# A change to a kernel

A Trainium2 kernel in raw Bass. Each change is traced through the code before it is run; then its result is given, and at the end why.

## The inputs

From the reference program:

~~~python
kernel_name = 'mk_xattn_ffn_d1_seqx_r2_35db0b'
~~~

The reference program's inputs, by name, type and shape:

~~~text
x: float32 [8, 1024, 512]
ctx_1024: float32 [8, 64, 512]
L0_xattn_ln_l_w: float32 [512]
L0_xattn_ln_l_b: float32 [512]
L0_xattn_ln_c_w: float32 [512]
L0_xattn_ln_c_b: float32 [512]
L0_xattn_Wq: float32 [512, 1024]
L0_xattn_Wkv: float32 [512, 2048]
L0_xattn_Wo: float32 [1024, 512]
L0_xattn_bo: float32 [512]
L0_ffn_clip_x: float32 [1]
L0_ffn_clip_down: float32 [1]
L0_ffn_w_gate: float32 [1408, 512]
L0_ffn_w_up: float32 [1408, 512]
L0_ffn_w_down: float32 [512, 1408]
~~~

## The kernel

This version passes the check below. Parts that the changes do not touch are left out, as marked.

~~~python
import numpy as np
import concourse.bass as bass
import concourse.mybir as mybir
from contextlib import ExitStack
fp32 = mybir.dt.float32
fp16 = mybir.dt.float16
bf16 = mybir.dt.bfloat16
i32 = mybir.dt.int32
ALU = mybir.AluOpType
ACT = mybir.ActivationFunctionType
AX = mybir.AxisListType
P = 128
NB, NTOK, D = 8, 1024, 512
SEQ, H, DH = 64, 16, 64
INNER = H * DH
FF = 1408
# ... lines 17 to 19 left out
DC = D // P
# ... lines 21 to 24 left out
NCTX = NB * SEQ
EPS = 1e-5
CLIP = 11.0
QMAX = 127.0
MAGIC = 1.5 * 2.0 ** 23
LN_GAIN = 2.0 ** 11
PROB_GAIN = 2.0 ** 14
OPER_TOP = 13
LN_REACH = float(np.sqrt(D)) * 1.0001
CTX_GAIN = 2.0 ** -9
WEIGHT_TOP = 10
KEY_GAIN = 2.0 ** -12
VALUE_GAIN = 2.0 ** -14
Q_BIAS_GAIN = 2.0 ** -18
RSQRT_OPS = 11
PSLOTS = 10
UNITS = FT + DC
SPLITS = ((0, 0), (0, 1), (1, 0))
def rsqrt(nc, dve, y, v, t, sem, base):
    k = [0]
    def done(ins):
        k[0] += 1
        ins.then_inc(sem, 1)
        dve.wait_ge(sem, base + k[0])
    done(nc.vector.tensor_scalar(y.bitcast(i32), v.bitcast(i32), 1, None, ALU.logical_shift_right))
    done(nc.vector.tensor_scalar(y.bitcast(i32), y.bitcast(i32), -1.0, float(0x5F3759DF), ALU.mult, ALU.add))
    for _ in range(3):
        done(nc.vector.tensor_tensor(t, v, y, ALU.mult))
        done(nc.vector.scalar_tensor_tensor(t, t, -0.5, y, ALU.mult, ALU.mult))
        done(nc.vector.scalar_tensor_tensor(y, t, 1.5, y, ALU.add, ALU.mult))
    assert k[0] == RSQRT_OPS
def split_products(nc, out, a_hi, a_lo, b_hi, b_lo, first, last):
    nc.tensor.matmul(out, a_hi, b_hi, start=first, stop=False)
    nc.tensor.matmul(out, a_hi, b_lo, start=False, stop=False)
    return nc.tensor.matmul(out, a_lo, b_hi, start=False, stop=last)
class Counter:
    def __init__(self, eng, sem):
        self.eng, self.sem, self.n = eng, sem, 0
    def __call__(self, ins):
        self.n += 1
        ins.then_inc(self.sem, 1)
        self.eng.wait_ge(self.sem, self.n)
class Kept:
    pass
def attention(nc, ctx, sem, keep, vectors, ctx_in, wq, wkv, wo, x_in, w_gate, w_up, w_down, kv_d, fold_d, x1_d, gate_up_q, down_q):
    sb = lambda n, s, d: ctx.enter_context(nc.sbuf_tensor(n, s, d))
    M = sb("M", [P, 2, DC, KT, P], fp16)
    kvb = sb("kvb", [P, 2, 2, IC, SEQ], fp16)
    cT = sb("cT", [P, 2, DC, NCTX], fp16)
    y = sb("y", [P, 2, D], fp32)
    y16 = sb("y16", [P, 2, 2, D], fp16)
    yT = sb("yT", [P, 2, 2, DC, GT], fp16)
    x = sb("x", [P, 4, TT, D], fp32)
    E = sb("E", [P, 2, KT, GT], fp32)
    p16 = sb("p16", [P, PSLOTS, 2, GT], fp16)
    VW = sb("VW", [P, 2, KT, D], fp16)
    esum = sb("esum", [P, GT], fp32)
    rtok = sb("rtok", [P, TT, H], fp32)
    rexp = sb("rexp", [P, TT, H, KS], fp32)
    stage = E[:, 1].rearrange("p t n -> p (t n)").bitcast(fp16).rearrange("p (k a q n) -> p k a q n", k=4, a=2, q=2)
    st = sb("st", [P, TT, 6], fp32)
    mv = sb("mv", [P, 2, TT, 2], fp32)
    rv = sb("rv", [P, 2, TT], fp32)
    rs = sb("rs", [P, 2, TT], fp32)
    rt = sb("rt", [P, 2, TT], fp32)
    st1 = sb("st1", [P, TT, 6], fp32)
    raw = sb("ffn_raw", [P, FF], fp32)
    quant = sb("ffn_quant", [P, FF], bf16)
    inv = sb("ffn_row_inv", [P, 2], fp32)
    magic = keep.magic
    cx, cf = E[:, 0, 0:TT], E[:, 0, TT:KT]
    wide = lambda half: half.rearrange("p (c n) -> p c n", c=DC)
    wk32 = wide(M[:, :, :, :, :].rearrange("p a c t u -> p (a c t u)").bitcast(fp32))
    wq32 = wide(x[:, 2:4].rearrange("p g t d -> p (g t d)"))
    wv32, wo32 = wide(E[:, 1].rearrange("p t n -> p (t n)")), E[:, 1]
    halves16 = lambda flat: flat.rearrange("p (a c n) -> p a c n", a=2, c=DC)
    parts16 = lambda flat: flat.rearrange("p (b a c s) -> p b a c s", b=NB, a=2, c=IC)
    vw_flat = VW[:, :, :, :].rearrange("p a t n -> p (a t n)")
    p_flat = p16[:, :, :, :].rearrange("p k a n -> p (k a n)")[:, 0:2 * DC * INNER]
    w16 = [halves16(vw_flat), halves16(E[:, 0].rearrange("p t n -> p (t n)").bitcast(fp16))]
# ... lines 105 to 111 stand in the diff
    cxs = sb("cx_stats", [P, TT, 6], fp32)
    cmv = sb("cx_mean_var", [P, TT, 2], fp32)
    cr = sb("cx_rstd", [P, 3, TT], fp32)
    cols = sb("vector_cols", [P, 4, DC], fp32)
    ones = sb("ones_row", [P, P], fp32)
    amax = sb("amax", [P, 8], fp32)
    reach = sb("amax_all", [P, 8], fp32)
    SL, SB, SC, WK, WQ, WV, WO = 0, 1, 2, 4, 5, 6, 7
    sc = sb("operand_scales", [P, 2, 8], fp32)
    ccol = sb("context_cols", [P, 2, DC], fp32)
    mcol = sb("key_cols", [P, DC], fp32)
    qb = sb("q_bias", [P, IC], fp32)
    tmp = sb("scale_tmp", [P, 4], fp32)
    warm = sb("table_warm", [P, 1], fp32)
    squares = sb("weight_squares", [P, 4, DC], fp32)
    misc = ctx.enter_context(nc.psum_tensor("misc", [P, 512], fp32))
    ring = [ctx.enter_context(nc.psum_tensor(f"ring{i}", [P, 512], fp32)) for i in range(4)]
    po = [ctx.enter_context(nc.psum_tensor(f"po{i}", [P, 512], fp32)) for i in range(2)]
    pd = ctx.enter_context(nc.psum_tensor("pd", [P, 512], fp32))
    x_loaded = [sem(f"x_loaded{i}") for i in range(4)]
    x1_stored = [sem(f"x1_stored{i}") for i in range(4)]
    keys_loaded, values_loaded, kv_stored = sem("keys_loaded"), sem("values_loaded"), sem("kv_stored")
    made, ld_vec, ld_c, ld_w, ld_misc = sem("made_by_pool"), sem("ld_vec"), sem("ld_c"), [[sem(f"ld_w{k}_{c}") for c in range(DC)] for k in range(4)], sem("ld_misc")
    const_turned, step, sig = sem("const_turned"), sem("open_step"), sem("clip_exp")
    c_centred, c_turned, c_full, c_lo = sem("c_centred"), sem("c_turned"), sem("c_full"), sem("c_lo")
    w_hi, w_lo = [sem("wk_hi"), sem("wv_hi")], [sem("wk_lo"), sem("wv_lo")]
    kv_ready, kv_hi, kv_lo = [sem("k_ready"), sem("v_ready")], [sem("k_hi"), sem("v_hi16")], [sem("k_lo"), sem("v_lo16")]
    q_turned, q_hi, q_lo = sem("q_turned"), sem("q_hi"), sem("q_lo")
    o_hi, o_lo = sem("wo_hi"), sem("wo_lo")
    squared, summed = [sem(f"squared{k}") for k in range(4)], sem("summed")
    spread_in, spread_out, scales = sem("spread_in"), sem("spread_out"), sem("scales")
    qb_ready, qb_split = sem("qb_ready"), sem("qb_split")
    bias_all, biases = sem("bias_all"), sem("biases")
    out_known = sem("out_known")
    fold_spilled, fold_loaded = [sem(f"fold_spilled{k}") for k in range(4)], sem("fold_loaded")
    ln_step, ln_y, y_hi, y_lo = sem("ln_step"), sem("ln_y"), sem("y_hi"), sem("y_lo")
    y_turned = [sem("y_turned0"), sem("y_turned1")]
    scores, capped, floored, exps, sums = sem("scores"), sem("capped"), sem("floored"), sem("exps"), sem("sums")
    dens, rdens, rden_turned = sem("dens"), sem("rdens"), sem("rden_turned")
    prob, prob_hi, prob_lo = sem("prob"), sem("prob_hi"), sem("prob_lo")
    x_biased, x_scaled = sem("x_biased"), sem("x_scaled")
    outs, outs_taken, x1_step, x1_seen = sem("outs"), sem("outs_taken"), sem("x1_step"), sem("x1_seen")
    m_psum, m_hi, m_lo = sem("m_psum"), sem("m_hi"), sem("m_lo")
    v_psum, v_hi, v_lo = sem("v_psum"), sem("v_hi"), sem("v_lo")
    magic_set, f_loaded, f_step, f_known = sem("magic_set"), sem("f_loaded"), sem("f_step"), sem("f_known")
    f_scaled, f_rounded, f_spilled = sem("f_scaled"), sem("f_rounded"), sem("f_spilled")
    keep.done = dict(magic_set=magic_set, scores=scores, m_psum=m_psum, v_psum=v_psum, f_spilled=f_spilled, x1_stored=x1_stored, x1_seen=x1_seen)
    xg = x_in.rearrange("b (j t p) d -> (b j) p t d", j=2, p=P)
    M2 = M[:, :, :, :, :].rearrange("p a c t (w u) -> p a c t w u", w=2)
    fold_units = fold_d.rearrange("a q r t n -> a (q r t) n").rearrange("a (h k p) n -> a k p h n", h=2, p=P)
    last_p16 = yT[:, :, :, :, :].rearrange("p j a c n -> p (j a c n)").rearrange("p (t a n) -> p t a n", t=KT, a=2)
    unit_tiles = lambda u: (2 * u, 2 * u + 1) if u < FT else ()
    unit_size = lambda u: 2 * D if u < FT else FF
    fold_operand = lambda b, kind: kv16[kind][:, 0] if b == 0 else kvb[:, kind]
    scaled_before = lambda u: 2 * min(u, FT) + max(u - FT, 0)
    def probs(g, a, t):
        return last_p16[:, t, a] if g == NG - 1 else p16[:, (KT * g + t) % PSLOTS, a]
    norm_slot = lambda g: g if g < 2 else 0
    def value_product(b, u):
        return po[u % 2] if b == 0 else ring[u % 4]
    STEPS = NG + 1
    def wait(eng, s, v):
        if v > 0:
            eng.wait_ge(s, v)
    def keys_folded_in(s):
        return (s - 1) // 2 + 1 if s >= 1 and s % 2 == 1 and s + 1 < NG else None
    def values_folded_in(s):
        return s // 2 if s % 2 == 0 and s < NG else None
    def highs_beside(s, t):
        if s == 1:
            return ((), (), (0,), (1,), (2, 3), (4,), (5,), (6, 7))[t]
        return (t + 2,) if s > 1 and t < 6 else ()
    def row_beside(s, t):
        return t // 2 if t % 2 == 1 and s + 1 < NG and (s > 1 or t >= 5) else None
    FOLD_AFTER = ((0, 1, 2, 3), (4, 5, 6, 7), (), ())
    def half_of(kind, a, n):
        return kv16[kind][:, :, a, n, :]
    def pair_product(n):
        return po[n % 2][:].rearrange("p (b s) -> p b s", b=NB)
    def on_sync(sp):
# ... lines 192 to 202 left out
        def load_opening():
            for k, v in enumerate(vectors[0:4]):
                sp.dma_start(vec_rows[DC * k:DC * k + DC, :], v.rearrange("(c p) -> c p", p=P)).then_inc(ld_vec, 16)
# ... lines 206 to 242 left out
        def load_unit(u):
# ... lines 244 to 247 left out
            if u < FT:
                for k, n in enumerate(unit_tiles(u)):
                    src = (w_gate, w_up)[n // FT].rearrange("(t p) d -> t p d", p=P)[n % FT]
                    sp.dma_start(raw[:, k * D:(k + 1) * D], src).then_inc(f_loaded, 16)
            else:
                sp.dma_start(raw[:], w_down.rearrange("(c p) i -> c p i", p=P)[u - FT]).then_inc(f_loaded, 16)
# ... lines 254 to 304 left out
    def on_gpsimd(pool):
        do = Counter(pool, made)
        do(nc.gpsimd.memset(keep.ident32[:], 0.0))
        do(nc.gpsimd.affine_select(out=keep.ident32[:], in_=keep.ident32[:], compare_op=ALU.not_equal, fill=1.0,
                                   base=0, pattern=[[-1, P]], channel_multiplier=1))
        do(nc.gpsimd.memset(keep.head_rows[:], 1.0))
        do(nc.gpsimd.affine_select(out=keep.head_rows[:], in_=keep.head_rows[:], compare_op=ALU.is_ge, fill=0.0,
                                   base=0, pattern=[[1, P]], channel_multiplier=-KS))
        do(nc.gpsimd.affine_select(out=keep.head_rows[:], in_=keep.head_rows[:], compare_op=ALU.is_ge, fill=0.0,
                                   base=KS - 1, pattern=[[-1, P]], channel_multiplier=KS))
        nc.gpsimd.memset(magic[:, 0:1], MAGIC).then_inc(magic_set, 1)
        nc.gpsimd.memset(magic[:, 1:2], -MAGIC).then_inc(magic_set, 1)
        def bias(g, t):
            pool.wait_ge(ln_y, 4 * g + t + 1)
            nc.gpsimd.tensor_tensor(x[:, g % 4, t], x[:, g % 4, t], keep.bo[:], ALU.add).then_inc(x_biased, 1)
        def add_up(g, t):
            pool.wait_ge(exps, 8 * g + t + 1)
            if t == 1:
                wait(pool, dens, g)
                nc.gpsimd.tensor_tensor(esum[:], E[:, g % 2, 0], E[:, g % 2, 1], ALU.add).then_inc(sums, 1)
            else:
                pool.wait_ge(sums, 7 * g + t - 1)
                nc.gpsimd.tensor_tensor(esum[:], esum[:], E[:, g % 2, t], ALU.add).then_inc(sums, 1)
# ... lines 328 to 341 left out
    def on_scalar(act):
# ... lines 343 to 392 left out
        def scale_unit(u):
            act.wait_ge(f_known, u + 1)
            for k in range(2) if u < FT else range(1):
                part = slice(k * D, (k + 1) * D) if u < FT else slice(0, FF)
                nc.scalar.activation(raw[:, part], raw[:, part], ACT.Identity, scale=inv[:, k:k + 1], bias=magic[:, 0:1]).then_inc(f_scaled, 1)
# ... lines 398 to 402 left out
        def weight_high(kind, c):
# ... lines 404 to 407 left out
            nc.scalar.activation(w16[kind][:, 0, c], (wk32, wv32)[kind][:, c], ACT.Copy,
                                 scale=sc[:, 0, (WK, WV)[kind]:(WK, WV)[kind] + 1]).then_inc(w_hi[kind], 1)
# ... lines 410 to 412 left out
        def q_high(n):
# ... lines 414 to 416 left out
            nc.scalar.activation(keep.wqT16[:, 0, n, :], ring[n % 4][:], ACT.Copy, scale=sc[:, 0, WQ:WQ + 1]).then_inc(q_hi, 1)
        def wo_high(k):
            if k == 0:
                act.wait_ge(scales, 5)
            nc.scalar.activation(keep.wo16[:, 0, 2 * k:2 * k + 2], wo32[:, 2 * k:2 * k + 2], ACT.Copy, scale=sc[:, 0, WO:WO + 1]).then_inc(o_hi, 1)
# ... lines 422 to 503 left out
    def on_vector(dve):
# ... lines 505 to 509 left out
                nc.vector.bn_stats(st[:, t, :], x[:, g % 4, t, :]).then_inc(ln_step, 1)
            ln.n += TT
        def norm_aggregates(g):
            dve.wait_ge(ln_step, ln.n)
            for t in range(TT):
                nc.vector.bn_aggr(mv[:, norm_slot(g), t, :], st[:, t, :]).then_inc(ln_step, 1)
            ln.n += TT
        def norm_rstd(first, last):
            part = slice(norm_slot(first), norm_slot(last) + 1)
            dve.wait_ge(ln_step, ln.n)
            ln(nc.vector.tensor_scalar(rv[:, part], mv[:, part, :, 1], 1.0 + EPS, EPS * EPS, ALU.mult, ALU.add))
            rsqrt(nc, dve, rs[:, part], rv[:, part], rt[:, part], ln_step, ln.n)
            ln.n += RSQRT_OPS
            ln(nc.vector.tensor_scalar(rs[:, part], rs[:, part], LN_GAIN, None, ALU.mult))
        def norm_rows(g, t):
            wait(dve, y_lo, 4 * g + t - 1)
            j = norm_slot(g)
            nc.vector.tensor_scalar(y[:, t % 2], x[:, g % 4, t], mv[:, j, t, 0:1], rs[:, j, t:t + 1], ALU.subtract, ALU.mult).then_inc(ln_y, 1)
        def low_y(g, t):
            dve.wait_ge(y_hi, 4 * g + t + 1)
            nc.vector.tensor_tensor(y16[:, t % 2, 1], y[:, t % 2], y16[:, t % 2, 0], ALU.subtract).then_inc(y_lo, 1)
        def fold_key(b, u):
            dve.wait_ge(m_hi, 8 * b + u + 1)
            nc.vector.scalar_tensor_tensor(M2[:, 1, u // 2, :, u % 2, :], ring[u % 4][:].rearrange("p (t u) -> p t u", t=KT),
                                           mcol[:, u // 2:u // 2 + 1], M2[:, 0, u // 2, :, u % 2, :], ALU.mult, ALU.subtract).then_inc(m_lo, 1)
        def fold_value(b, q):
            dve.wait_ge(v_hi, 8 * b + q + 1)
            nc.vector.scalar_tensor_tensor(stage[:, q // 2, 1, q % 2], value_product(b, q)[:], VALUE_GAIN, stage[:, q // 2, 0, q % 2],
                                           ALU.mult, ALU.subtract).then_inc(v_lo, 1)
        def fold(s, u):
            if keys_folded_in(s) is not None:
                fold_key(keys_folded_in(s), u)
            elif values_folded_in(s) is not None:
                fold_value(values_folded_in(s), u)
        def invert(g):
            dve.wait_ge(dens, g + 1)
            nc.vector.reciprocal(rtok[:].rearrange("p t h -> p (t h)"), pd[:, 0:TT * H]).then_inc(rdens, 1)
            dve.wait_ge(rdens, 2 * g + 1)
            nc.vector.tensor_copy(rexp[:], rtok[:].rearrange("p t (h a) -> p t h a", a=1).broadcast_to((P, TT, H, KS))).then_inc(rdens, 1)
        def divide(g, t):
            if t == 0:
                dve.wait_ge(rden_turned, g + 1)
            dve.wait_ge(exps, 8 * g + t + 1)
            nc.vector.tensor_tensor(E[:, g % 2, t], E[:, g % 2, t], pd[:], ALU.mult).then_inc(prob, 1)
        def low(g, t):
            dve.wait_ge(prob_hi, 8 * g + t + 1)
            nc.vector.tensor_tensor(probs(g, 1, t), E[:, g % 2, t], probs(g, 0, t), ALU.subtract).then_inc(prob_lo, 1)
        def take(g, t):
            if t == 0:
                dve.wait_ge(x_scaled, g + 1)
            dve.wait_ge(outs, 4 * g + t + 1)
            xt, row = x[:, g % 4, t], keep.rows[:, TT * g + t]
            nc.vector.tensor_tensor_reduce(xt, po[t % 2][:], xt, keep.out_scale[:], -3e38,
                                           ALU.add, ALU.max, row[:, 2:3]).then_inc(outs_taken, 1)
            dve.wait_ge(outs_taken, 4 * g + t + 1)
            nc.vector.bn_stats(st1[:, t, :], xt).then_inc(x1_step, 1)
            nc.vector.tensor_reduce(row[:, 3:4], xt, AX.X, ALU.min)
            dve.wait_ge(x1_step, 4 * g + t + 1)
            ins = nc.vector.bn_aggr(row[:, 0:2], st1[:, t, :])
            if t == TT - 1:
                ins.then_inc(x1_seen, 1)
        def unit_range(u):
            dve.wait_ge(f_loaded, 16 * (2 * min(u + 1, FT) + max(u + 1 - FT, 0)))
            if u < FT:
                scale = keep.row_scale[:, :, :].rearrange("p w t -> p (w t)")[:, 2 * u:2 * u + 2]
                src = raw[:, 0:2 * D].rearrange("p (t d) -> p t d", t=2)
            else:
                scale, src = keep.down_scale[:, u - FT:u - FT + 1], raw[:]
            n = 2 if u < FT else 1
            nc.vector.tensor_reduce(scale, src, AX.X, ALU.max, apply_absolute_value=True).then_inc(f_step, 1)
            dve.wait_ge(f_step, 2 * u + 1)
            nc.vector.tensor_scalar(scale, scale, 1.0 / QMAX, None, ALU.mult).then_inc(f_step, 1)
            dve.wait_ge(f_step, 2 * u + 2)
            wait(dve, f_scaled, scaled_before(u))
            nc.vector.reciprocal(inv[:, 0:n], scale).then_inc(f_known, 1)
        def round_unit(u):
            n = unit_size(u)
            dve.wait_ge(f_scaled, scaled_before(u + 1))
            wait(dve, f_spilled, 16 * u)
            nc.vector.tensor_scalar(quant[:, 0:n], raw[:, 0:n], MAGIC, QMAX, ALU.subtract, ALU.min).then_inc(f_rounded, 1)
# ... lines 590 to 599 stand in the diff
            do(nc.vector.tensor_scalar(top.bitcast(i32), top.bitcast(i32), 1, 0x7F800000, ALU.logical_shift_right, ALU.bitwise_and))
            do(nc.vector.reciprocal(sc[:, 0, k:k + 1], top))
            do(nc.vector.tensor_scalar(sc[:, 1, k:k + 1], top, 2.0 ** (64 - WEIGHT_TOP), None, ALU.mult))
            nc.vector.tensor_scalar(sc[:, 0, k:k + 1], sc[:, 0, k:k + 1], 2.0 ** (WEIGHT_TOP - 64), None, ALU.mult).then_inc(scales, 1)
            dve.wait_ge(scales, count)
        def scale_by_sum(k, sums, done, count):
            dve.wait_ge(summed, done)
            do(nc.vector.tensor_reduce(reach[:, k:k + 1], sums, AX.X, ALU.add))
            weight_scale(k, count)
        def rows_seen(k, slot):
            dve.wait_ge(squared[k - WK], DC)
            do(nc.vector.tensor_reduce(amax[:, k:k + 1], squares[:, k - WK], AX.X, ALU.max))
            nc.vector.tensor_scalar(diag[:, slot], keep.ident32[:], amax[:, k:k + 1], None, ALU.mult).then_inc(spread_in, 1)
        def scale_by_rows(k, spread, done, count):
            dve.wait_ge(spread_out, done)
            do(nc.vector.tensor_reduce(reach[:, k:k + 1], spread, AX.X, ALU.max))
            weight_scale(k, count)
        def weight_low(kind, c):
            k = (WK, WV)[kind]
            dve.wait_ge(w_hi[kind], c + 1)
            nc.vector.scalar_tensor_tensor(w16[kind][:, 1, c], (wk32, wv32)[kind][:, c], sc[:, 0, k:k + 1], w16[kind][:, 0, c],
                                           ALU.mult, ALU.subtract).then_inc(w_lo[kind], 1)
        def kv_low(kind, n):
            dve.wait_ge(kv_hi[kind], n + 1)
            nc.vector.tensor_tensor(half_of(kind, 1, n), pair_product(n), half_of(kind, 0, n), ALU.subtract).then_inc(kv_lo[kind], 1)
        def q_low(n):
            dve.wait_ge(q_hi, n + 1)
            nc.vector.scalar_tensor_tensor(keep.wqT16[:, 1, n, :], ring[n % 4][:], sc[:, 0, WQ:WQ + 1], keep.wqT16[:, 0, n, :],
                                           ALU.mult, ALU.subtract).then_inc(q_lo, 1)
        def wo_low(k):
            dve.wait_ge(o_hi, k + 1)
            nc.vector.scalar_tensor_tensor(keep.wo16[:, 1, 2 * k:2 * k + 2], wo32[:, 2 * k:2 * k + 2], sc[:, 0, WO:WO + 1],
                                           keep.wo16[:, 0, 2 * k:2 * k + 2], ALU.mult, ALU.subtract).then_inc(o_lo, 1)
        def vectors_seen():
            do(nc.vector.memset(ones[:], 1.0))
            do(nc.vector.memset(q_parts_flat, 0.0))
            do(nc.vector.memset(keep.bounds[:, 0:1], 2 * CLIP))
# ... lines 637 to 655 stand in the diff
                                    CTX_GAIN, ALU.mult, ALU.mult).then_inc(scales, 1)
            dve.wait_ge(scales, 1)
        def context_stats():
            dve.wait_ge(ld_c, 16)
            for t in range(TT):
                nc.vector.bn_stats(cxs[:, t, :], cx[:, t, :]).then_inc(step, 1)
            for t in range(TT):
                dve.wait_ge(step, do.n + t + 1)
                nc.vector.bn_aggr(cmv[:, t, :], cxs[:, t, :]).then_inc(step, 1)
            do.n += 2 * TT
            dve.wait_ge(step, do.n)
            do(nc.vector.tensor_scalar(cr[:, 2], cmv[:, :, 1], EPS, None, ALU.add))
            rsqrt(nc, dve, cr[:, 0], cr[:, 2], cr[:, 1], step, do.n)
            do.n += RSQRT_OPS
        def context_centre():
            for t in range(TT):
                nc.vector.tensor_scalar(cx[:, t, :], cx[:, t, :], cmv[:, t, 0:1], cr[:, 0, t:t + 1], ALU.subtract, ALU.mult).then_inc(c_centred, 1)
        def split_q_bias():
            dve.wait_ge(qb_ready, 1)
            do(nc.vector.tensor_scalar(tmp[:, 0:1], sc[:, 0, WQ:WQ + 1], sc[:, 0, SB:SB + 1], Q_BIAS_GAIN, ALU.mult, ALU.mult))
            do(nc.vector.tensor_scalar(qb[:], pd[:, 0:IC], tmp[:, 0:1], None, ALU.mult))
            for h in range(2):
                rows = slice(64 * h, 64 * h + 64)
                own = [q_parts_flat[rows, a].rearrange("p (j z s) -> p j z s", j=2, s=KS)[:, :, 0:16:5, :] for a in range(2)]
                spread = qb[rows, :].rearrange("p (j i s) -> p j i s", j=2, s=1).broadcast_to((64, 2, 4, KS))
                do(nc.vector.tensor_copy(own[0], spread))
                nc.vector.tensor_tensor(own[1], spread, own[0], ALU.subtract).then_inc(qb_split, 1)
        def score_scales():
            do(nc.vector.tensor_tensor(tmp[:, 1:2], sc[:, 1, WQ:WQ + 1], sc[:, 1, SC:SC + 1], ALU.mult))
            do(nc.vector.tensor_tensor(tmp[:, 1:2], tmp[:, 1:2], sc[:, 1, WK:WK + 1], ALU.mult))
            do(nc.vector.tensor_scalar(keep.score_scale[:], tmp[:, 1:2], sc[:, 1, SL:SL + 1],
                                       -(DH ** -0.5) * 2.0 ** OPER_TOP / (LN_GAIN * CTX_GAIN * KEY_GAIN), ALU.mult, ALU.mult))
            do(nc.vector.tensor_scalar(tmp[:, 2:3], tmp[:, 1:2], sc[:, 1, SB:SB + 1], -(DH ** -0.5) / (Q_BIAS_GAIN * CTX_GAIN),
                                       ALU.mult, ALU.mult))
        def score_biases():
            dve.wait_ge(bias_all, 1)
            do(nc.vector.tensor_tensor(bias_sel[:].rearrange("p (n s) -> p n s", s=KS), misc[:].rearrange("p (n s) -> p n s", s=KS),
                                       keep.own_row[:].rearrange("p (a s) -> p a s", a=1).broadcast_to((P, NCTX // KS, KS)), ALU.mult))
            do(nc.vector.tensor_reduce(keep.score_bias[:], bias_sel[:].rearrange("p (n s) -> p n s", s=KS), AX.X, ALU.add))
            nc.vector.tensor_scalar(keep.score_bias[:], keep.score_bias[:], tmp[:, 2:3], CLIP, ALU.mult, ALU.add).then_inc(biases, 1)
        def output_scales():
            do(nc.vector.tensor_tensor(tmp[:, 3:4], sc[:, 1, WO:WO + 1], sc[:, 1, SC:SC + 1], ALU.mult))
            do(nc.vector.tensor_scalar(keep.out_scale[:], tmp[:, 3:4], sc[:, 1, WV:WV + 1], 1.0 / (PROB_GAIN * CTX_GAIN * VALUE_GAIN),
                                       ALU.mult, ALU.mult))
            nc.vector.reciprocal(keep.out_unscale[:], keep.out_scale[:]).then_inc(out_known, 1)
            dve.wait_ge(sig, 1)
            do(nc.vector.tensor_scalar(keep.clips[:], keep.clips[:], 1.0, None, ALU.add))
            do(nc.vector.reciprocal(keep.clips[:], keep.clips[:]))
            do(nc.vector.tensor_scalar(keep.clips[:], keep.clips[:], 1.0 / QMAX, None, ALU.mult))
        vectors_seen()
        vectors_known()
        context_stats()
        context_centre()
        scale_by_sum(WK, po[1][:, 0:DC], 1, 2)
        for c in range(DC):
            dve.wait_ge(c_full, c + 1)
            if c == 1:
                do(nc.vector.tensor_scalar(cf[:, c], ring[c][:], ccol[:, 0, c:c + 1], ccol[:, 1, c:c + 1], ALU.mult, ALU.add))
            nc.vector.tensor_tensor(cT[:, 1, c, :], cf[:, c], cT[:, 0, c, :], ALU.subtract).then_inc(c_lo, 1)
            weight_low(0, c)
        norm_stats(0)
        kv_low(0, 0)
        scale_by_sum(WV, pd[:, 0:DC], 2, 3)
        kv_low(0, 1)
        norm_aggregates(0)
        for n in range(2, IC):
            kv_low(0, n)
            if n == 5:
                scale_by_rows(WQ, misc[:, 0:P], 2, 4)
            if n < 6:
                weight_low(1, n - 2)
            if n == 2:
                norm_stats(1)
            if n == 3:
                norm_aggregates(1)
                rows_seen(WQ, 0)
            if n == 4:
                norm_rstd(0, 1)
            if n == 5:
                q_low(0)
# ... lines 736 to 740 left out
        for n in range(IC):
# ... lines 742 to 755 left out
            if n == 4:
                scale_by_rows(WO, pd[:, 0:P], 3, 5)
# ... lines 758 to 843 left out
    def on_tensor(pe):
# ... lines 845 to 863 left out
                ins = split_products(nc, ring[t % 4][:], M[:, 0, c, t], M[:, 1, c, t], yT[:, g % 2, 0, c], yT[:, g % 2, 1, c],
                                     c == 0, c == DC - 1)
            ins.then_inc(scores, 1)
        def denominators(g):
            pe.wait_ge(sums, 7 * g + 7)
            wait(pe, prob, 8 * g)
            for t in range(TT):
                ins = nc.tensor.matmul(pd[:, t * H:(t + 1) * H], esum[:, t * P:(t + 1) * P], keep.head_cols[:], start=True, stop=True)
            ins.then_inc(dens, 1)
        def turn_back(g):
            pe.wait_ge(rdens, 2 * g + 2)
            for t in range(TT):
                ins = nc.tensor.transpose(pd[:, t * P:(t + 1) * P], rexp[:, t].rearrange("p h s -> p (h s)"), keep.ident32[:])
            ins.then_inc(rden_turned, 1)
        def fold_keys(b, c):
            u = 2 * c
            kb = fold_operand(b, 0)
            if c == 0 and b > 0:
                pe.wait_ge(keys_loaded, 16 * b)
            if c >= 2:
                pe.wait_ge(m_lo, 8 * b + u - 2)
            elif b == 0:
                pe.wait_ge(kv_lo[0], IC)
                pe.wait_ge(q_lo, IC)
            else:
                pe.wait_ge(capped, 8 * (2 * b - 1) + 4 + u + 2)
            w = slice(c * P, (c + 1) * P)
            for q in range(IC):
                for n, (i, j) in enumerate(SPLITS):
                    for h in range(2):
                        at = slice(64 * h, 64 * h + 64)
                        out = ring[(u + h) % 4][:].rearrange("p (t q s) -> p t q s", t=KT, q=IC)[:, :, q, :]
                        ins = nc.tensor.matmul(out, keep.wqT16[at, i, q, w],
                                               kb[at, j, q, :].rearrange("p (t s) -> p t s", t=KT),
                                               start=(n == 0), stop=(n == 2), tile_position=(64 * h, 0))
                        if q == IC - 1 and n == 2:
                            ins.then_inc(m_psum, 1)
        def fold_values(b, k):
            u = 2 * k
            vb = fold_operand(b, 1)
            if k == 0 and b > 0:
                pe.wait_ge(values_loaded, 16 * b)
            if b == 0:
                pe.wait_ge(o_lo, k + 1)
                if k == 0:
                    pe.wait_ge(kv_lo[1], IC)
                else:
                    pe.wait_ge(v_lo, u)
            elif k >= 2:
                pe.wait_ge(v_lo, 8 * b + u - 2)
            else:
                pe.wait_ge(capped, 8 * (2 * b) + 4 + u + 2)
            for n, (i, j) in enumerate(SPLITS):
                for h in range(2):
                    at = slice(64 * h, 64 * h + 64)
                    for half in range(2):
                        q = u + half
                        ins = nc.tensor.matmul(value_product(b, u + h)[64 * half:64 * half + 64, :], vb[at, i, q, :],
                                               keep.wo16[at, j, q], start=(n == 0), stop=(n == 2), tile_position=(64 * h, 64 * half))
                    if n == 2:
                        ins.then_inc(v_psum, 1)
        def fold(s, u):
            if u % 2 == 1:
                return
            if keys_folded_in(s) is not None:
                fold_keys(keys_folded_in(s), u // 2)
            elif values_folded_in(s) is not None:
                fold_values(values_folded_in(s), u // 2)
        def output(g, t, between):
            if t == 0:
                pe.wait_ge(fold_loaded, 32 * (g // 2 + 1))
            if g == 0 and t == 0:
                pe.wait_ge(v_lo, 8)
            wait(pe, outs_taken, 4 * g + t - 1)
            w = slice(t * P, (t + 1) * P)
            for k in range(KT):
                if t == 0:
                    pe.wait_ge(prob_lo, 8 * g + k + 1)
                ins = split_products(nc, po[t % 2][:], probs(g, 0, k)[:, w], probs(g, 1, k)[:, w], VW[:, 0, k], VW[:, 1, k],
                                     k == 0, k == KT - 1)
# ... lines 944 to 952 stand in the diff
                nc.tensor.matmul(po[0][:, 0:2 * P], half[:, 0:P], half, start=True, stop=True)
        def weight_sum(k, sums):
            pe.wait_ge(squared[k], DC)
            nc.tensor.matmul(sums, ones[:], squares[:, k], start=True, stop=True).then_inc(summed, 1)
        def spread_rows(slot, to, count):
            pe.wait_ge(spread_in, count)
            nc.tensor.matmul(to, ones[:], diag[:, slot], start=True, stop=True).then_inc(spread_out, 1)
        def product_chunk(kind, n, c):
            w = slice(n * P, (n + 1) * P)
            return split_products(nc, po[n % 2][:], w16[kind][:, 0, c, w], w16[kind][:, 1, c, w], (cT, cTv)[kind][:, 0, c, :], (cT, cTv)[kind][:, 1, c, :],
                                  c == 0, c == DC - 1)
        def first_products():
            for c in range(DC):
                pe.wait_ge(c_lo, c + 1)
                pe.wait_ge(w_hi[0], c + 1)
                pe.wait_ge(w_lo[0], c + 1)
                for n in range(2):
                    ins = product_chunk(0, n, c)
                    if c == DC - 1:
                        ins.then_inc(kv_ready[0], 1)
        def product(kind, n):
            if n >= 2:
                pe.wait_ge(kv_lo[kind], n - 1)
            else:
                pe.wait_ge(kv_lo[0], IC - 1 + n)
            if n == 0:
                pe.wait_ge(made, 5 + 2 * DC)
                pe.wait_ge(w_lo[1], DC)
            for c in range(DC):
                ins = product_chunk(kind, n, c)
            ins.then_inc(kv_ready[kind], 1)
        def project_bias(n):
            for c in range(DC):
                ins = nc.tensor.matmul(pd[:, n:n + 1], wq32[:, c, n * P:(n + 1) * P], cols[:, 1, c:c + 1], start=(c == 0), stop=(c == DC - 1))
            if n == IC - 1:
                ins.then_inc(qb_ready, 1)
        def bias_product():
            pe.wait_ge(qb_split, 2)
            for i in range(4):
                for m, (a, b) in enumerate(SPLITS):
                    for h in range(2):
                        rows = slice(64 * h, 64 * h + 64)
                        for j in range(2):
                            n, col = 4 * j + i, 64 * h + 32 * j
                            ins = nc.tensor.matmul(misc[col:col + 32, :], q_parts_flat[rows, a, n * 32:(n + 1) * 32], kv16[0][rows, :, b, n, :],
                                                   start=(i == 0 and m == 0), stop=(i == 3 and m == 2), tile_position=(64 * h, col))
            ins.then_inc(bias_all, 1)
        def turn_q(n):
            if n < 4:
                pe.wait_ge(c_full, n + 1)
            else:
                pe.wait_ge(q_lo, n - 3)
            for c in range(DC):
                ins = nc.tensor.transpose(ring[n % 4][:, c * P:(c + 1) * P], wq32[:, c, n * P:(n + 1) * P], keep.ident32[:])
            ins.then_inc(q_turned, 1)
        pe.wait_ge(made, 5)
# ... lines 1009 to 1015 stand in the diff
            for c in range(DC):
                ins = nc.tensor.transpose(ring[c][:, t * P:(t + 1) * P], cx[:, t, c * P:(c + 1) * P], keep.ident32[:])
                if t == TT - 1:
                    ins.then_inc(c_turned, 1)
        weight_sum(0, po[1][:, 0:DC])
        run_in(20)
        first_products()
        for c in range(DC):
            pe.wait_ge(ld_w[1][c], 16)
        turn_q(0)
        turn_q(1)
        weight_sum(2, pd[:, 0:DC])
        for n in range(2, IC):
            product(0, n)
            if n < 4:
                turn_q(n)
            if n == 2:
                pe.wait_ge(scales, 3)
            project_bias(n - 2)
            if n == 4:
                spread_rows(0, misc[:, 0:P], 2)
            if n > 5:
                turn_q(n - 2)
        for n in range(IC):
            product(1, n)
            if n < 2:
                turn_q(n + 6)
                project_bias(n + 6)
            if 3 <= n < 7:
                fold_keys(0, n - 3)
            if n == 4:
                pe.wait_ge(qb_split, 2)
                spread_rows(1, pd[:, 0:P], 3)
                bias_product()
        for s in range(NG):
            more = s + 1 < NG
            for t in range(KT):
                score(s, t)
                if s == 0 and t % 2 == 1:
                    fold_values(0, t // 2)
                if s == 1 and t == 1:
                    denominators(0)
                if s == 1 and t == 2:
                    turn_back(0)
            def between(k):
                if k == 0:
                    denominators(s)
                else:
                    turn_back(s)
            for t in range(TT):
                if s > 0:
                    output(s - 1, t, between)
                    for u in FOLD_AFTER[t]:
                        fold(s, u)
        for t in range(TT):
            output(NG - 1, t, lambda k: None)
    return on_sync, on_gpsimd, on_scalar, on_vector, on_tensor
def ffn(nc, ctx, sem, keep, gate_up_q, down_q, x1_d, h_d, out):
    sb = lambda n, s, d: ctx.enter_context(nc.sbuf_tensor(n, s, d))
    w = keep.w
    done = keep.done
    xa2 = sb("xa", [P, 2, TT, D], fp32)
    xq = sb("xq", [P, TT, D], bf16)
    xqT = sb("xqT", [P, 2, DC, GT], bf16)
    sg = sb("sg", [P, 4, GT], fp32)
    xa3 = sb("xa3", [P, TT, D], fp32)
    gate_scale = sb("gate_scale", [P, FT], fp32)
    rowq, rtmp, rvar, far, one = keep.rowq, keep.rtmp, keep.rvar, keep.far, keep.one
    hscale = sb("hscale", [P, FT], fp32)
    hmax = sb("hmax", [P, FT], fp32)
    hmax_g = sb("hmax_g", [P, FT], fp32)
    down = sb("down", [P, D], fp32)
    magic = keep.magic
    ones = sb("ones", [P, P], fp32)
    diag = sb("scale_diag", [P, DC, P], fp32)
    hb = sb("hb", [P, 5, FT, GT], fp32)
    hq = w[:, 0:2].rearrange("p j (i n) -> p j i n", n=GT)
    xa = [xa2[:, 0], xa2[:, 1],
          xqT[:, :, :, :].rearrange("p j c n -> p (j c n)").bitcast(fp32).rearrange("p (t d) -> p t d", t=TT), xa3[:]]
    pg = [ctx.enter_context(nc.psum_tensor(f"pg{i}", [P, 512], fp32)) for i in range(4)]
# ... lines 1096 to 1136 left out
    do = [0]
    def range_of_rows(dve, first, last):
# ... lines 1139 to 1143 left out
        c(nc.vector.tensor_scalar(rvar[:, part], stats[:, :, 1], EPS, None, ALU.add))
# ... lines 1145 to 1150 left out
        do[0] = c.n
# ... lines 1152 to 1155 left out
    keep.fetch, keep.range_of_rows, keep.centre = fetch, range_of_rows, centre
# ... lines 1157 to 1210 left out
    def on_gpsimd(pool):
# ... lines 1212 to 1218 left out
        for q in range(NG):
            slot = (2 + q) % 4
            pool.wait_ge(r_loaded[slot], 16 * (q // 4) + 16)
            for t in range(TT if q < NG - 1 else TT - 1):
                pool.wait_ge(down_taken, 4 * q + t + 1)
                nc.gpsimd.tensor_tensor(xa[slot][:, t], xa[slot][:, t], sg[:, t], ALU.add).then_inc(added, 1)
# ... lines 1225 to 1248 left out
    def on_vector(dve):
# ... lines 1250 to 1253 left out
        nc.vector.tensor_reduce(one[:, 0:1], far[:], AX.X, ALU.max).then_inc(range_in, 1)
# ... lines 1255 to 1263 left out
        nc.vector.memset(ones[:], 1.0).then_inc(ones_set, 1)
        do_(nc.vector.tensor_scalar(hscale[:], keep.row_scale[:, 1, :], one[:, 2:3], None, ALU.mult))
        nc.vector.tensor_scalar(gate_scale[:], keep.row_scale[:, 0, :], one[:, 2:3], None, ALU.mult).then_inc(scales_ready, 1)
        def round_x(g, part):
# ... lines 1268 to 1276 left out
            if part == 2:
# ... lines 1278 to 1280 left out
                nc.vector.tensor_scalar(xq[:], xa[j], MAGIC, MAGIC, ALU.add, ALU.subtract).then_inc(x_rounded, 1)
# ... lines 1282 to 1286 left out
        def reach(g, i):
            dve.wait_ge(hs, FT * g + i + 1)
            nc.vector.tensor_reduce(hmax_g[:, i:i + 1], hb[:, HOME[g], i], AX.X, ALU.max, apply_absolute_value=True).then_inc(reaches, 1)
        for slot in range(4):
            dve.wait_ge(done["x1_stored"][slot], 16 * NG // 4)
        for c in range(DC):
            nc.vector.tensor_scalar(diag[:, c], keep.ident32[:], keep.down_scale[:, c:c + 1], None, ALU.mult).then_inc(ones_set, 1)
        for g in range(NG):
            if HOME[g] < 2:
                wait(dve, h_stored[HOME[g]], 16 * stores_of(HOME[g], g))
            for i in range(FT):
                hidden(g, i)
                if i > 0:
                    reach(g, i - 1)
                if i in (1, 2, 3) and g + 1 < NG:
                    round_x(g + 1, i - 1)
            reach(g, FT - 1)
# ... lines 1304 to 1307 left out
        nc.vector.tensor_reduce(one[:, 1:2], hmax[:], AX.X, ALU.max).then_inc(range_in, 1)
# ... lines 1309 to 1337 left out
        nc.vector.tensor_tensor(xa[slot][:, TT - 1], xa[slot][:, TT - 1], sg[:, TT - 1], ALU.add).then_inc(last_added, 1)
    def on_tensor(pe):
# ... lines 1340 to 1361 left out
        for t in range(TT):
            pe.wait_ge(x_step, TT + t + 1)
            for c in range(DC):
                ins = nc.tensor.transpose(pu[t][:, c * P:(c + 1) * P], xa[0][:, t, c * P:(c + 1) * P], keep.ident32[:])
# ... lines 1366 to 1371 left out
        for c in range(DC):
            ins = nc.tensor.matmul(pg[0][:, c * P:(c + 1) * P], ones[:], diag[:, c], start=True, stop=True)
# ... lines 1374 to 1395 left out
def program(nc, x, ctx_in, ln_l_w, ln_l_b, ln_c_w, ln_c_b, wq, wkv, wo, bo, clip_x, clip_down, w_gate, w_up, w_down, out):
    with ExitStack() as ctx:
        sb = lambda n, s, d: ctx.enter_context(nc.sbuf_tensor(n, s, d))
        keep = Kept()
        keep.ident32 = sb("ident32", [P, P], fp32)
        keep.head_cols = sb("head_cols", [P, H], fp32)
        keep.head_rows = sb("head_rows", [H, P], fp32)
        keep.own_row = sb("own_row", [P, KS], fp32)
        keep.bo = sb("bo", [P, D], fp32)
        keep.clips = sb("clips", [P, 2], fp32)
        keep.row_scale = sb("row_scale", [P, 2, FT], fp32)
        keep.score_bias = sb("score_bias", [P, NCTX // KS], fp32)
        keep.score_scale = sb("score_scale", [P, 1], fp32)
        keep.bounds = sb("score_bounds", [P, 2], fp32)
        keep.out_scale = sb("out_scale", [P, 1], fp32)
        keep.out_unscale = sb("out_unscale", [P, 1], fp32)
        keep.rows = sb("x1_rows", [P, NG * TT, 4], fp32)
        keep.down_scale = sb("down_scale", [P, DC], fp32)
        keep.magic = sb("magic", [P, 2], fp32)
        keep.rowq = sb("rowq", [P, NG * TT], fp32)
        keep.rtmp = sb("rtmp", [P, NG * TT], fp32)
        keep.rvar = sb("rvar", [P, NG * TT], fp32)
        keep.far = sb("far", [P, NG * TT], fp32)
        keep.one = sb("one", [P, 12], fp32)
        keep.w = sb("w", [P, 3, FT * D], bf16)
        halves = keep.w[:, :, :].rearrange("p k n -> p (k n)").bitcast(fp16)
        keep.wqT16 = halves[:, 0:2 * IC * D].rearrange("p (a c n) -> p a c n", a=2, c=IC)
        keep.wo16 = halves[:, 2 * IC * D:4 * IC * D].rearrange("p (a c n) -> p a c n", a=2, c=IC)
# ... lines 1424 to 1429 left out
        with ExitStack() as signals:
            sem = lambda n: signals.enter_context(nc.semaphore(n))
# ... lines 1432 to 1478 left out
~~~

## The check

Each version is built for the chip and then run in the instruction-level simulator with its race detector on. The run must end, and the outputs must be finite and agree with the reference within bounds. A version can fail by a data race, a semaphore race, a deadlock, NaN or inf, wrong values, a read of memory that it has not written, or a refusal by the build. The simulator fills memory that was never written with NaN and refuses most reads of bytes that still belong to an earlier tile. The race detector takes semaphore waits and drains, with what follows from them, as order. Queue order serves between TensorE's matmuls and transposes, except in the row-tile case below; on another engine it does not order a compute instruction's write after an earlier compute instruction's read, whatever the distance. It also counts as data races, when nothing orders them, two engines on one PSUM bank and 32-partition quadrant, reads included; two matmuls from different row tiles of one tiling mode into one bank and quadrant; and two Pool instructions in which different Q7 cores both read or both write the same 16 partitions, the cores being counted from each operand's start partition. A wait on an engine's compute instruction covers its earlier compute instructions. Most reads of SBUF or PSUM bytes last written under another tensor's name are refused, padding included.

## Change 1, to the kernel above

~~~diff
--- before.py
+++ after.py
@@ -105,7 +105,7 @@
     cTv = yT[:, 1]
     kv16 = [parts16(p_flat), parts16(vw_flat)]
     diag = raw[:, 0:2 * P].rearrange("p (k n) -> p k n", k=2)
-    fourths = raw[:, 2 * P:2 * P + 4 * DC]
+    row_reach = raw[0:4 * DC, 2 * P:2 * P + 4 * DC]
     vec_rows = raw[0:4 * DC, 4 * P:5 * P]
     q_parts_flat = raw[:, 5 * P:7 * P].bitcast(fp16).rearrange("p (a n) -> p a n", a=2)
     bias_sel = p16[:, :, :, :].rearrange("p k a n -> p (k a n)")[:, 2 * DC * INNER:].bitcast(fp32)[:, 0:NCTX]
@@ -590,10 +590,11 @@
         do = Counter(dve, step)
         def vector_scales():
             top = reach[:, SL:SC + 1]
+            do(nc.vector.tensor_scalar(top, top, 2.0 ** -40, None, ALU.max))
             do(nc.vector.tensor_scalar(top.bitcast(i32), top.bitcast(i32), 0x7F800000, None, ALU.bitwise_and))
             do(nc.vector.reciprocal(sc[:, 0, SL:SC + 1], top))
-            do(nc.vector.tensor_scalar(sc[:, 1, SL:SC + 1], top, 2.0 ** (96 - OPER_TOP), None, ALU.mult))
-            do(nc.vector.tensor_scalar(sc[:, 0, SL:SC + 1], sc[:, 0, SL:SC + 1], 2.0 ** (OPER_TOP - 96), None, ALU.mult))
+            do(nc.vector.tensor_scalar(sc[:, 1, SL:SC + 1], top, 2.0 ** -OPER_TOP, None, ALU.mult))
+            do(nc.vector.tensor_scalar(sc[:, 0, SL:SC + 1], sc[:, 0, SL:SC + 1], 2.0 ** OPER_TOP, None, ALU.mult))
         def weight_scale(k, count):
             top = reach[:, k:k + 1]
             do(nc.vector.tensor_scalar(top, top, 2.0 ** -80, None, ALU.max))
@@ -637,19 +638,16 @@
             do(nc.vector.memset(keep.bounds[:, 1:2], -CLIP))
             dve.wait_ge(made, 2)
             do(nc.vector.tensor_reduce(keep.own_row[:], keep.ident32[:].rearrange("p (h s) -> p s h", s=KS), AX.X, ALU.add))
+            dve.wait_ge(ld_vec, 64)
+            do(nc.vector.tensor_reduce(amax[0:4 * DC, 0:1], vec_rows, AX.X, ALU.max, apply_absolute_value=True))
+            nc.vector.tensor_scalar(row_reach, keep.ident32[0:4 * DC, 0:4 * DC], amax[0:4 * DC, 0:1], None, ALU.mult).then_inc(spread_in, 1)
             dve.wait_ge(const_turned, 2)
             do(nc.vector.tensor_scalar(keep.head_cols[:], misc[:, 4 * DC:4 * DC + H], 1.0 / PROB_GAIN, None, ALU.mult))
             do(nc.vector.tensor_copy(cols[:].rearrange("p k c -> p (k c)"), misc[:, 0:4 * DC]))
-            flat = cols[:].rearrange("p k c -> p (k c)")
-            do(nc.vector.tensor_tensor(fourths, flat, flat, ALU.mult))
-            nc.vector.tensor_tensor(fourths, fourths, fourths, ALU.mult).then_inc(spread_in, 1)
         def vectors_known():
             dve.wait_ge(spread_out, 1)
-            top = reach[:, 0:4]
-            do(nc.vector.tensor_reduce(top, misc[:, 0:4 * DC].rearrange("p (k c) -> p k c", k=4), AX.X, ALU.add))
-            do(nc.vector.tensor_scalar(top, top, 2.0 ** -120, None, ALU.max))
-            do(nc.vector.tensor_scalar(top.bitcast(i32), top.bitcast(i32), 2, 0x7F800000, ALU.logical_shift_right, ALU.bitwise_and))
-            do(nc.vector.tensor_scalar(reach[:, SC:SC + 1], reach[:, SC:SC + 1], reach[:, SC + 1:SC + 2], LN_REACH * 2.0 ** 0.25, ALU.add, ALU.mult))
+            do(nc.vector.tensor_reduce(reach[:, 0:4], pd[:, 0:4 * DC].rearrange("p (k c) -> p k c", k=4), AX.X, ALU.max))
+            do(nc.vector.tensor_scalar(reach[:, SC:SC + 1], reach[:, SC:SC + 1], reach[:, SC + 1:SC + 2], LN_REACH, ALU.add, ALU.mult))
             vector_scales()
             do(nc.vector.tensor_scalar(mcol[:], cols[:, 0, :], sc[:, 0, SL:SL + 1], KEY_GAIN * 2.0 ** -OPER_TOP, ALU.mult, ALU.mult))
             nc.vector.tensor_scalar(ccol[:].rearrange("p k c -> p (k c)"), cols[:, 2:4, :].rearrange("p k c -> p (k c)"), sc[:, 0, SC:SC + 1],
@@ -944,9 +942,9 @@
                 if k == 1 and t in (1, 2):
                     between(t - 1)
             ins.then_inc(outs, 1)
-        def sum_vectors():
+        def spread_vectors():
             pe.wait_ge(spread_in, 1)
-            nc.tensor.matmul(misc[:, 0:4 * DC], ones[:], fourths, start=True, stop=True).then_inc(spread_out, 1)
+            nc.tensor.matmul(pd[:, 0:4 * DC], ones[0:4 * DC], row_reach, start=True, stop=True).then_inc(spread_out, 1)
         def run_in(count):
             half = keep.ident32[:].bitcast(bf16)
             for _ in range(count):
@@ -1009,7 +1007,7 @@
         nc.tensor.transpose(misc[:, 4 * DC:4 * DC + H], keep.head_rows[:], keep.ident32[0:H, 0:H]).then_inc(const_turned, 1)
         pe.wait_ge(ld_vec, 64)
         nc.tensor.transpose(misc[:, 0:4 * DC], vec_rows, keep.ident32[0:4 * DC, 0:4 * DC]).then_inc(const_turned, 1)
-        sum_vectors()
+        spread_vectors()
         run_in(48)
         for t in range(TT):
             pe.wait_ge(c_centred, t + 1)
~~~

### Trace

1. Hunks in order.
 - `fourths` (raw columns 256:272, all partitions) becomes `row_reach`, raw partitions 0:16, columns 256:272.
 - `vector_scales` gains a max with 2^-40, and its gains lose the 2^±96.
 - `vectors_seen` gains a wait on `ld_vec`, a reduce of `vec_rows` into `amax[0:16, 0:1]`, and a diagonal write to `row_reach` that increments `spread_in`. It loses the two fourth-power operations.
 - `vectors_known` reads `pd[:, 0:16]` with a max instead of `misc` with an add, and drops the floor and the shift by 2.
 - `sum_vectors` becomes `spread_vectors`, writing `pd[:, 0:16]` from `ones[0:16]` and `row_reach`. The call is renamed.

2. Bytes in `raw`. With P=128 and DC=4, `diag` holds columns 0:256, `row_reach` 256:272, `vec_rows` 512:640 and `q_parts_flat` 640:896. Nothing overlaps. All are views of the one tensor `raw`, so no name change arises.

3. Are the new DVE reads backed by writes? `load_opening` issues four DMAs into rows 0:4, 4:8, 8:12 and 12:16 of `vec_rows`, each adding 16 to `ld_vec`. The new `dve.wait_ge(ld_vec, 64)` therefore demands all four in full, and the Trainium skill's DMA page says only the full count means the data has landed. The reduce runs over [16, 128] and writes all of `amax[0:16, 0:1]` inside `do(...)`, which waits on `step`. The next instruction reads that column as a pointer scalar only after the wait. `keep.ident32[0:16, 0:16]` was covered by `dve.wait_ge(made, 2)`. Every element of `row_reach` is written, with zeros off the diagonal. All operands start at partition 0.

4. Matmul operands. `ones[0:4 * DC]` is [16, 128] and `row_reach` is [16, 16], giving [128, 16] in `pd`. Column j is the sum over 16 partitions of the diagonal, so it is the absolute maximum of row j on every partition. `ones` was memset with a `do` wait before `spread_in` reached 1, and `pe.wait_ge(spread_in, 1)` covers both. Column j = 4k+c matches the reading `"p (k c) -> p k c", k=4`, so the max over c gives vector k's maximum.

5. Could the reordered waits lock? DVE now signals `spread_in` before waiting `const_turned` 2. PE performs both transposes, each raising `const_turned`, and then waits `spread_in`. DVE needs only `made` and `ld_vec` to reach its signal; PE needs `made` 5 and `ld_vec`. There is no cycle. `spread_in` still runs 1, 2, 3 (here and in `rows_seen`), and `spread_out` still runs 1, 2, 3.

6. PSUM conflict: the old path made PE wait until DVE had copied `misc`. That wait no longer follows the copies, so DVE may read `misc` while PE runs the new matmul. The matmul writes `pd`, a separate 2 KiB bank, and `run_in` writes `po[0]`; the context transposes write `ring`. The next printed PE write to `misc` is `spread_rows(0, misc[:, 0:P], 2)` at n=4, long after `first_products` has waited on `c_lo`. DVE raises `c_lo` after `vectors_seen`, so the `misc` reads are covered.

7. Reuse of `pd`: DVE reads it after `spread_out` 1, in a `do`. The next printed writer is `weight_sum(2, pd[:, 0:DC])`, which follows `first_products`. That waits `c_lo` 1 through 4, raised after `vectors_known`, so the write is ordered after the read and after the small-K matmul. `project_bias` comes later still. Scalar lines left out cannot be checked for `pd`.

8. Reuse of `raw`: `load_unit`'s leading waits are left out. The new DVE read of `vec_rows` and the PE read of `row_reach` end before `spread_out` 1 is consumed, at the same early stage as the old `fourths` matmul and well before `bias_product`, which reads the same tensor's `q_parts_flat`. No printed line suggests an earlier overwrite.

9. Counts on `step`. `vectors_seen` trades one `do` for one. `vectors_known` goes from four to two, plus one new in `vector_scales`. `context_stats` uses `do.n`, and its per-instruction offsets follow that, so the total need not be fixed.

10. Scale arithmetic. Formerly the exponent divided by four left an offset near 2^-96, undone by the gains. Now `top` is the true power of two: `sc[:, 1]` is top·2^-13 and `sc[:, 0]` is 2^13/top. The two are exact inverses, as before, and their consumers use them in matching pairs. With a zero bias vector, the max gives 2^-40 and `sc[:, 0]` 2^53, finite; its product with zero biases is zero.

11. Could tighter tops overflow fp16? For ones as weights, the old effective top was 8 (sum 512, exponent 136, shifted to 34); the new one is 1, so values grow.
 - Scaled vector entries are below 2^14. `SC` uses (w+b)·√512·1.0001, which bounds the context's whole norm, so after `CTX_GAIN` the norm stays below 2^5.
 - The weight scale halves the exponent, leaving norms below 2^10.5, so keys and values are below 2^15.5, about 46341, under fp16's 65504.
 - `M`: a key norm of 2^15.5 times a query row of 2^10.5 is 2^26. `mcol` is below 2^(14-13-12) = 2^-11, giving 2^15, which fits.
 - Query bias: 512 terms of 2^10.5·2^14 are 2^33.5, times 2^-18 is 2^15.5, which fits.
 - `VW`: 2^26·2^-14 is 2^12.

 The bounds hold with the new scales.

12. In-place bits. The new max writes fp32 `top`, then the `i32` view is masked after a `do` wait. `weight_scale` has the same max in front of its own bit operation, and 0x7F800000 in a pure bitwise operation is a raw pattern. Should the fp32 matmul round a maximum a hair below a power of two, the entry reaches about 2^14, still in range.

13. Weighing. No fault was found. The riskiest access is the new write of `pd` while DVE still reads `misc`; the separate bank clears it, and the `c_lo` waits in `first_products` order the next use of `pd`. The residue is left-out scalar and sync lines. The forecast is a pass.

Verdict before the run: it passes the check (chance of passing: 90 in 100).

### Result

The version passed the check. It also gave the right result on a Trainium2 chip.

## Why change 1 passed

A near version deadlocked:

~~~text
DeadlockException: Deadlock detected!
simulate(): machine quiescent with 57 timeline(s) still parked — deadlock:
  core 0 I-1473: parked on SemWait { wait: SyncWait { sync_type: semaphore, id: 160, ant_name: Some("scales"), wait_mode: sem_ge_imm, wait_value: Some(1), wait_reg: None }, receive_overhead_ns: 4 }
  core 0 I-4118: parked on SemWait { wait: SyncWait { sync_type: semaphore, id: 159, ant_name: Some("spread_out"), wait_mode: sem_ge_imm, wait_value: Some(1), wait_reg: None }, receive_overhead_ns: 7 }
[cut]
~~~

From that version to this one:

~~~diff
--- before.py
+++ after.py
@@ -1008,4 +1008,5 @@
         pe.wait_ge(ld_vec, 64)
         nc.tensor.transpose(misc[:, 0:4 * DC], vec_rows, keep.ident32[0:4 * DC, 0:4 * DC]).then_inc(const_turned, 1)
+        spread_vectors()
         run_in(48)
         for t in range(TT):
~~~

The handshake around the rewritten matmul is the easiest place to break. DVE in `vectors_known` stops at `dve.wait_ge(spread_out, 1)`. The first increment can come only from `spread_vectors`, which runs only if `on_tensor` contains `spread_vectors()`; the `def` alone emits nothing. The later producer, `spread_rows`, stands behind `first_products`, which waits on `c_lo`, and DVE raises `c_lo` only after `vectors_known`.

The near version lacks that one call. Its message shows a wait on `spread_out` for 1, likely DVE's, and a wait on `scales` for 1, likely another engine's: the first `scales` increment is the `ccol` write, which comes after the blocked wait. The rule comes from the code: a wait must have an increment that is emitted and does not itself depend on that wait.

With the call present, PE needs only `made`, `ld_vec` and `spread_in`, all reachable. The other exposed point is the bank. DVE may still be copying `misc` after raising `spread_in`, and the matmul writes `pd`, a separate bank. The next printed write to `pd`, `weight_sum(2, pd[:, 0:DC])`, follows the `c_lo` waits.

The trace in hindsight. The forecast was right. Step 5 decided it: it set DVE's signal against PE's wait and found no cycle, with the call taken as renamed in step 1; step 6 closed the bank question through `pd`. It did not say that this call is the only source of the first `spread_out` increment. Two figures in the trace do not hold as written, and neither changes the verdict. Step 9 says `vectors_known` goes from four `do` calls to two; with the unchanged `mcol` write it goes from five to three, and the drop of two is right. Step 11's 2^12 for `VW` uses a per-row bound on `wo16`, but the product sums over 64 partitions, that is over rows; entries below 2^10.5 give only 2^15.5·2^13.5·2^-14 = 2^15, which still fits fp16. Recounted: columns 256:272; old effective top 8 for vectors of ones; 2^53 for a zero bias; keys below 2^15.5. Steps 7 and 8 leaned on left-out scalar and `load_unit` lines, and the count to 3 in step 5 on a left-out second `rows_seen` call. The pass settles those doubts for the checker, and the correct chip result supports the new scaling on that run.

To carry over. When a cross-engine reduction is rewritten and its helper renamed, confirm that the helper is still called, and that each waited count has an emitted increment that does not sit behind that same wait. If a copy moves after the signal, check that the consumer writes another PSUM bank.
